# A change to a kernel

A Trainium2 kernel in raw Bass. Each change is traced through the code before it is run; then its result is given, and at the end why.

## The inputs

From the reference program:

~~~python
kernel_name = 'mk_metaformer_d1_conv_nchw512_r4_11ce72'
~~~

The reference program's inputs, by name, type and shape:

~~~text
x: float32 [4, 128, 16, 16]
L0_conv_gamma: float32 [128]
L0_conv_beta: float32 [128]
L0_conv_Wqkv: float32 [384, 128]
L0_conv_bqkv: float32 [384]
L0_conv_Wproj: float32 [128, 128]
L0_conv_bproj: float32 [128]
L0_ffn_qidx: int32 [128, 128]
L0_ffn_scales: float32 [1024]
L0_ffn_W: float32 [128, 128]
~~~

## The kernel

This version passes the check below.

~~~python
from contextlib import ExitStack
import concourse.bass as bass
from concourse import mybir
ALU = mybir.AluOpType
ACT = mybir.ActivationFunctionType
AX_X = mybir.AxisListType.X
F32 = mybir.dt.float32
I32 = mybir.dt.int32
NF4 = [-1.0, -0.6961928009986877, -0.5250730514526367, -0.39491748809814453, -0.28444138169288635,
       -0.18477343022823334, -0.09105003625154495, 0.0, 0.07958029955625534, 0.16093020141124725,
       0.24611230194568634, 0.33791524171829224, 0.44070982933044434, 0.5626170039176941,
       0.7229568362236023, 1.0]
NF4_BLOCK = 16
EPS_CHANNEL = 1e-6
EPS_ATTN = 1e-5
EPS_FFN = 1e-5
def metaformer_kernel(nc, x, gamma, beta, wqkv, bqkv, wproj, bproj, qidx, scales, wffn, out):
    B, C, HH, WW = x.shape
    T = HH * WW
    NH = 8
    D = C // NH
    P = 128
    NT = T // P
    GH = 4
    R = P // GH
    NG = NH // GH
    NGRP = B * NG
    NB = B * NH
    NJ = T // R
    NE = 12
    L = B - 1
    assert C == P and NT == 2 and D == 16 and T == 256 and R == 2 * D and B == 4
    MROW = (D, 0)
    x_v = x.rearrange("b c h w -> b c (h w)")
    out_v = out.rearrange("b c h w -> b c (h w)")
    col = lambda v: v.rearrange("(c a) -> c a", a=1)
    with ExitStack() as ctx:
        def sb(name, shape, dt=F32):
            return ctx.enter_context(nc.sbuf_tensor(name, shape, dt))
        def pb(name, shape):
            return ctx.enter_context(nc.psum_tensor(name, shape, F32))
        def sem(name):
            return ctx.enter_context(nc.semaphore(name))
        xs = sb("xs", [P, B, T])
        xb = sb("xb", [P, B, T])
        ident, cmat, avg = sb("ident", [P, P]), sb("cmat", [P, P]), sb("avg", [P, P])
        gcol, bcol, bpcol = sb("gcol", [P, 1]), sb("bcol", [P, 1]), sb("bpcol", [P, 1])
        braw, bsum = sb("braw", [P, 3]), sb("bsum", [P, 3])
        mask, ones = sb("mask", [P, NG]), sb("ones", [P, NG])
        bpv = sb("bpv", [P, 1])
        Q, K, V = range(3)
        bqk = sb("bqk", [P, 2, NG])
        wqkv_n = sb("wqkv_n", [P, 3, C])
        wproj_n, wffn_n = sb("wproj_n", [P, C]), sb("wffn_n", [P, C])
        wqk_t = sb("wqk_t", [P, 2, C])
        wv_t = sb("wv_t", [P, C])
        wx_t = sb("wx_t", [P, 2, C])
        wproj_t, wffn_t = wx_t[:, 0, :], wx_t[:, 1, :]
        qidx_i, qidx_f = sb("qidx_i", [P, C], I32), sb("qidx_f", [P, C])
        scale_s = sb("scale_s", [P, C // NF4_BLOCK])
        pick = sb("pick", [P, len(NF4), C])
        lora_s = sb("lora_s", [P, C // NF4_BLOCK, NF4_BLOCK])
        w2_t, w2c_t = sb("w2_t", [P, C]), sb("w2c_t", [P, C])
        wl_t = sb("wl_t", [P, 2, C])
        eps1, eps2 = sb("eps1", [P, 1]), sb("eps2", [P, 1])
        sq1, ln1v, rs1 = sb("sq1", [P, B, T]), sb("ln1v", [P, B, T]), sb("rs1", [P, B, T])
        tc = sb("tc", [P, B, T])
        qt = sb("qt", [P, B, NG, T])
        kt = sb("kt", [P, B, NG, T])
        vp = sb("vp", [P, B, NT, NH, R])
        mx = sb("mx", [P, NB, NT])
        ex = sb("ex", [P, NE, NT, T])
        ob = sb("ob", [P, B, NG, NJ, R])
        rden = sb("rden", [P, B, NJ, NG])
        on = sb("on", [P, B, NJ, NG, D])
        ot = sb("ot", [P, B, T])
        x1c = sb("x1c", [P, B, T])
        sq2, ln2v, rs2 = sb("sq2", [P, B, T]), sb("ln2v", [P, B, T]), sb("rs2", [P, B, T])
        cen = sb("cen", [P, T])
        fr = sb("fr", [P, B, T])
        res = sb("res", [P, B, T])
        S0, S1, S2, E0, E1, OB, MA, MB = (pb(n, [P, 2 * T]) for n in ("S0", "S1", "S2", "E0", "E1", "OB", "MA", "MB"))
        x_in = [sem(f"x_in{b}") for b in range(B)]
        wqkv_in, affine_in, braw_in = sem("wqkv_in"), sem("affine_in"), sem("braw_in")
        wproj_in, wffn_in, nf4_in, bproj_in = sem("wproj_in"), sem("wffn_in"), sem("nf4_in"), sem("bproj_in")
        fill_ok, ident_ok, cmat_ok, eps_ok = sem("fill_ok"), sem("ident_ok"), sem("cmat_ok"), sem("eps_ok")
        vones_ok, mask_ok, bsum_ok, bqk_ok = sem("vones_ok"), sem("mask_ok"), sem("bsum_ok"), sem("bqk_ok")
        pe_bb, pe_bpv, bpv_ok, xb_ok = sem("pe_bb"), sem("pe_bpv"), sem("bpv_ok"), sem("xb_ok")
        nf4_step, lora_ok = sem("nf4_step"), sem("lora_ok")
        pe_w, wqk_ok, wv_ok, pe_w2, w2_ok, pe_wx, wx_ok = (
            sem(n) for n in ("pe_w", "wqk_ok", "wv_ok", "pe_w2", "w2_ok", "pe_wx", "wx_ok"))
        pe_w2c, w2c_ok, pe_wl, wl_ok = (sem(n) for n in ("pe_w2c", "w2c_ok", "pe_wl", "wl_ok"))
        pe_c1, sq1_ok, pe_v1, ln1_ok, rs1_ok, tc_ok = (
            sem(n) for n in ("pe_c1", "sq1_ok", "pe_v1", "ln1_ok", "rs1_ok", "tc_ok"))
        pe_k, pe_q, k_ok, k1_ok, q_ok, pe_v, v_ok = (
            sem(n) for n in ("pe_k", "pe_q", "k_ok", "k1_ok", "q_ok", "pe_v", "v_ok"))
        pe_max, max_ok = sem("pe_max"), sem("max_ok")
        m_in = [sem(f"m_in{g}") for g in range(NGRP)]
        pe_s, ex_ok, pe_av, ob_ok = sem("pe_s"), sem("ex_ok"), sem("pe_av"), sem("ob_ok")
        rden_ok, on_ok, ot_ok = sem("rden_ok"), sem("on_ok"), sem("ot_ok")
        pe_x1, x1_ok, pe_c2, sq2_ok, pe_v2, ln2_ok, rs2_ok = (
            sem(n) for n in ("pe_x1", "x1_ok", "pe_c2", "sq2_ok", "pe_v2", "ln2_ok", "rs2_ok"))
        pe_f, fr_ok, res_ok, stored = (sem(n) for n in ("pe_f", "fr_ok", "res_ok", "stored"))
        cen_ok, late_sq = sem("cen_ok"), sem("late_sq")
        (last_ex, last_av, last_ob, last_rden, last_on, last_ot, last_c2, last_sq, last_v2, last_ln, last_rs,
         last_x1, last_x1c, last_f, last_fr, last_res) = (sem("last_" + n) for n in (
             "ex", "av", "ob", "rden", "on", "ot", "c2", "sq", "v2", "ln", "rs", "x1", "x1c", "f", "fr", "res"))
        UNITS = (NB - 2 * GH) // 2
        FIRST_LATE = NB - 2 * GH
        def max_heads(u):
            return (2 * GH + 2 * u, 2 * GH + 2 * u + 1)
        def exp_heads(u):
            g, r = divmod(u, 2)
            return (GH * g + 2, GH * g + 3) if r == 0 else (GH * g, GH * g + 1)
        EXP_ORDER = [v for u in range(UNITS) for v in exp_heads(u)] + list(range(FIRST_LATE, NB))
        EXP_AT = {v: n for n, v in enumerate(EXP_ORDER)}
        def max_bank(v):
            return (S0, S1, S2, OB)[v % GH] if v < 2 * GH else (S0, S1, S2)[(v - 2 * GH) % 3]
        def max_before(v):
            return v - GH if v < 2 * GH + 3 else v - 3
        def exp_bank(n):
            return (E0, E1)[n % 2] if n < FIRST_LATE else (S0, E0, E1, S1, S2, S0, E0, E1)[n - FIRST_LATE]
        CENTER1, VAR1 = (None, None, None, 0), (None, None, None, 1)
        KQ, VAL = (None, None, 1, 3), (None, 2, 4, 9)
        DIVIDE, PROJ = (5, 8), (6, 9)
        CENTER2, VAR2, GATE = (7, 10), (8, 11), (9,)
        W2, W2C, WL = 5, 7, 11
        LATE_G, LATE_B = NGRP - 3, L - 1
        def av_at(u):
            g, r = divmod(u - 2, 2)
            return g if r == 0 and 0 <= g < LATE_G else None
        def due(units, u):
            return units.index(u) if u in units else None
        def front(b):
            return (E0, E1, E0, OB)[b]
        LA, LX, LG = (OB, E0), (S1, S2), (S0, E1)
        def x1_bank(b):
            return S1 if b == LATE_B else MB
        block = ctx.enter_context(nc.Block())
        @block.sync
        def _(sp):
            sp.dma_start(xs[:, 0, :], x_v[0]).then_inc(x_in[0], 16)
            sp.dma_start(wqkv_n[:, :, :], wqkv.rearrange("(a p) c -> p a c", p=P)).then_inc(wqkv_in, 16)
            sp.dma_start(xs[:, 1, :], x_v[1]).then_inc(x_in[1], 16)
            with nc.allow_non_contiguous_dma(reason="small vectors, one element per partition"):
                for part in (Q, K, V):
                    sp.dma_start(braw[:, part:part + 1],
                                 bqkv.rearrange("(h p d a) -> p h d a", h=NH, p=3, a=1)[part]).then_inc(braw_in, 16)
            sp.dma_start(xs[:, 2, :], x_v[2]).then_inc(x_in[2], 16)
            sp.dma_start(wproj_n[:, :], wproj).then_inc(wproj_in, 16)
            sp.dma_start(wffn_n[:, :], wffn).then_inc(wffn_in, 16)
            sp.dma_start(qidx_i[:, :], qidx).then_inc(nf4_in, 16)
            sp.dma_start(scale_s[:, :], scales.rearrange("(o j) -> o j", o=P)).then_inc(nf4_in, 16)
            sp.dma_start(xs[:, 3, :], x_v[3]).then_inc(x_in[3], 16)
            with nc.allow_non_contiguous_dma(reason="the maxima, one element per partition, into rows"):
                for v in range(NB):
                    g, i = divmod(v, GH)
                    b, gi = divmod(g, NG)
                    row = R * i + MROW[gi]
                    sp.wait_ge(max_ok, v + 1)
                    sp.dma_start(qt[row:row + 1, b, gi, :], mx[:, v, :]).then_inc(m_in[g], 16)
            for b in range(L):
                sp.wait_ge(res_ok, b + 1)
                sp.dma_start(out_v[b], res[:, b, :]).then_inc(stored, 16)
            for t in range(NT):
                sp.wait_ge(last_res, t + 1)
                sp.dma_start(out_v[L][:, t * P:(t + 1) * P], res[:, L, t * P:(t + 1) * P]).then_inc(stored, 16)
            sp.wait_ge(stored, 16 * (L + NT))
        @block.gpsimd
        def _(pool):
            pool.wait_ge(fill_ok, 1)
            pool.affine_select(out=cmat[:, :], in_=cmat[:, :], compare_op=ALU.not_equal, fill=1.0 - 1.0 / C, base=0,
                               pattern=[[-1, P]], channel_multiplier=1).then_inc(cmat_ok, 1)
            pool.wait_ge(fill_ok, 2)
            pool.affine_select(out=ident[:, :], in_=ident[:, :], compare_op=ALU.not_equal, fill=1.0, base=0,
                               pattern=[[-1, P]], channel_multiplier=1).then_inc(ident_ok, 1)
            with nc.allow_non_contiguous_dma(reason="small vectors, one element per partition"):
                pool.dma_start(bpcol[:, :], col(bproj)).then_inc(bproj_in, 16)
            pool.memset(vp[:, :, :, :, D:R].rearrange("p b t h r -> p (b t h) r"), 1.0).then_inc(vones_ok, 1)
            pool.wait_ge(nf4_in, 32)
            pool.tensor_copy(qidx_f[:, :], qidx_i[:, :]).then_inc(nf4_step, 1)
            pool.wait_ge(nf4_step, 1)
            for k, value in enumerate(NF4):
                pool.tensor_scalar(pick[:, k, :], qidx_f[:, :], float(k), value, ALU.is_equal, ALU.mult).then_inc(nf4_step, 1)
            pool.wait_ge(bpv_ok, 1)
            for b in range(B):
                pool.wait_ge(x_in[b], 16)
                pool.tensor_scalar(xb[:, b, :], xs[:, b, :], bpv[:, 0:1], None, ALU.add).then_inc(xb_ok, 1)
            n, half = 1 + len(NF4), len(NF4) // 2
            while half:
                pool.wait_ge(nf4_step, n)
                pool.tensor_tensor(pick[:, 0:half, :], pick[:, 0:half, :], pick[:, half:2 * half, :], ALU.add).then_inc(nf4_step, 1)
                n, half = n + 1, half // 2
            pool.wait_ge(nf4_step, n)
            pool.tensor_tensor(lora_s[:, :, :], pick[:, 0, :].rearrange("o (j k) -> o j k", k=NF4_BLOCK),
                               scale_s[:, :].unsqueeze(2).to_broadcast([P, C // NF4_BLOCK, NF4_BLOCK]),
                               ALU.mult).then_inc(lora_ok, 1)
            for b in range(L):
                pool.wait_ge(fr_ok, b + 1)
                pool.tensor_tensor(res[:, b, :], fr[:, b, :], x1c[:, b, :], ALU.add).then_inc(res_ok, 1)
        @block.scalar
        def _(act):
            act.preload_act_table_set("natural_log_exp_and_others")
            with nc.allow_non_contiguous_dma(reason="small vectors, one element per partition"):
                act.dma_start(gcol[:, :], col(gamma)).then_inc(affine_in, 16)
                act.dma_start(bcol[:, :], col(beta)).then_inc(affine_in, 16)
            act.wait_ge(eps_ok, 2)
            def square1(b):
                act.wait_ge(pe_c1, b + 1)
                act.activation(sq1[:, b, :], front(b)[:, 0:T], ACT.Square).then_inc(sq1_ok, 1)
            def rstd1(b):
                act.wait_ge(pe_v1, b + 1)
                act.activation(ln1v[:, b, :], front(b)[:, T:2 * T], ACT.Ln, bias=eps1[:, 0:1], scale=1.0 + EPS_ATTN).then_inc(ln1_ok, 1)
                act.wait_ge(ln1_ok, b + 1)
                act.activation(rs1[:, b, :], ln1v[:, b, :], ACT.Exp, scale=-0.5).then_inc(rs1_ok, 1)
            def keep_q(b):
                act.wait_ge(pe_q, b + 1)
                for gi in range(NG):
                    act.activation(qt[:, b, gi, :], MA[:, T:2 * T], ACT.Identity, bias=bqk[:, Q, gi:gi + 1],
                                   scale=mask[:, gi:gi + 1]).then_inc(q_ok, 1)
            def keep_k1():
                act.wait_ge(pe_k, 2)
                for gi in range(NG):
                    act.activation(kt[:, 1, gi, :], MB[:, 0:T], ACT.Identity, bias=bqk[:, K, gi:gi + 1],
                                   scale=mask[:, gi:gi + 1]).then_inc(k1_ok, 1)
            def keep_v(b):
                act.wait_ge(pe_v, b + 1)
                if b == 0:
                    act.wait_ge(vones_ok, 1)
                act.activation(vp[:, b, :, :, 0:D].rearrange("p t h d -> p (t h) d"),
                               MA[:, 0:T].rearrange("p (x d) -> p x d", d=D), ACT.Copy).then_inc(v_ok, 1)
            def exponential(v):
                n = EXP_AT[v]
                act.wait_ge(pe_s, n + 1)
                if v >= NE:
                    act.wait_ge(pe_av, (v - NE) // GH + 1)
                act.activation(ex[:, v % NE, :, :].rearrange("p t q -> p (t q)"), exp_bank(n)[:, :], ACT.Exp,
                               scale=float(D) ** -0.5).then_inc(ex_ok, 1)
            def exponential_half(v, h):
                n = EXP_AT[v]
                act.wait_ge(pe_s, n + 1)
                act.wait_ge(pe_av, (v - NE) // GH + 1)
                act.activation(ex[:, v % NE, :, h * P:(h + 1) * P],
                               exp_bank(n)[:, :].rearrange("p (t q) -> p t q", t=NT)[:, :, h * P:(h + 1) * P], ACT.Exp,
                               scale=float(D) ** -0.5).then_inc(last_ex, 1)
            def square2(b):
                act.wait_ge(pe_c2, b + 1)
                act.activation(sq2[:, b, :], MA[:, 0:T], ACT.Square).then_inc(sq2_ok, 1)
            def rstd2(b):
                act.wait_ge(pe_v2, b + 1)
                act.activation(ln2v[:, b, :], MA[:, T:2 * T], ACT.Ln, bias=eps2[:, 0:1]).then_inc(ln2_ok, 1)
                act.wait_ge(ln2_ok, b + 1)
                act.activation(rs2[:, b, :], ln2v[:, b, :], ACT.Exp, scale=-0.5).then_inc(rs2_ok, 1)
            square1(0)
            rstd1(0)
            square1(1)
            rstd1(1)
            act.wait_ge(bqk_ok, 2)
            keep_q(0)
            square1(2)
            rstd1(2)
            keep_q(1)
            keep_k1()
            act.wait_ge(pe_wx, 1)
            act.activation(wx_t[:, :, :].rearrange("c a o -> c (a o)"), E1[:, 0:T], ACT.Copy).then_inc(wx_ok, 1)
            keep_v(0)
            act.wait_ge(pe_bpv, 1)
            act.wait_ge(bproj_in, 16)
            act.activation(bpv[:, :], MA[:, 0:1], ACT.Identity, bias=bpcol[:, 0:1]).then_inc(bpv_ok, 1)
            for u in range(UNITS):
                for v in exp_heads(u):
                    exponential(v)
                b = due(VAL, u)
                if b is not None:
                    keep_v(b)
                b = due(CENTER1, u)
                if b is not None:
                    square1(b)
                b = due(VAR1, u)
                if b is not None:
                    rstd1(b)
                b = due(KQ, u)
                if b is not None:
                    keep_q(b)
                b = due(CENTER2, u)
                if b is not None:
                    square2(b)
                b = due(VAR2, u)
                if b is not None:
                    rstd2(b)
            for v in range(FIRST_LATE, FIRST_LATE + GH):
                exponential(v)
            for h in range(NT):
                for v in range(FIRST_LATE + GH, NB):
                    exponential_half(v, h)
            rstd2(2)
            def last_square(t):
                act.wait_ge(last_c2, t + 1)
                act.activation(sq2[:, L, t * P:(t + 1) * P], LX[t][:, 0:P], ACT.Square).then_inc(last_sq, 1)
            def last_log(t):
                act.wait_ge(last_v2, t + 1)
                act.activation(ln2v[:, L, t * P:(t + 1) * P], LX[t][:, T:T + P], ACT.Ln, bias=eps2[:, 0:1]).then_inc(last_ln, 1)
            def last_rstd(t):
                act.wait_ge(last_ln, t + 1)
                act.activation(rs2[:, L, t * P:(t + 1) * P], ln2v[:, L, t * P:(t + 1) * P], ACT.Exp, scale=-0.5).then_inc(last_rs, 1)
            last_square(0)
            last_log(0)
            last_square(1)
            last_rstd(0)
            last_log(1)
            last_rstd(1)
        @block.vector
        def _(dve):
            dve.memset(cmat[:, :], -1.0 / C).then_inc(fill_ok, 1)
            dve.memset(ident[:, :], 0.0).then_inc(fill_ok, 1)
            dve.memset(avg[:, :], 1.0 / C).then_inc(fill_ok, 1)
            dve.memset(eps1[:, :], EPS_ATTN * EPS_CHANNEL).then_inc(eps_ok, 1)
            dve.memset(eps2[:, :], EPS_FFN).then_inc(eps_ok, 1)
            dve.wait_ge(ident_ok, 1)
            dve.tensor_reduce(mask[:, :], ident[:, :].rearrange("p (i g d) -> p g i d", i=GH, g=NG), mybir.AxisListType.XY,
                              ALU.add).then_inc(mask_ok, 1)
            for gi in range(NG):
                dve.tensor_reduce(ones[:, gi:gi + 1], ident[:, MROW[gi]:P:R], AX_X, ALU.add).then_inc(mask_ok, 1)
            wt = S2[:, 0:3 * C].rearrange("c (h p d) -> c p h d", h=NH, p=3)
            dve.wait_ge(pe_w, 1)
            for part in (K, Q):
                dve.tensor_copy(wqk_t[:, part, :].rearrange("c (h d) -> c h d", d=D), wt[:, part]).then_inc(wqk_ok, 1)
            dve.tensor_copy(wv_t[:, :].rearrange("c (h d) -> c h d", d=D), wt[:, V]).then_inc(wv_ok, 1)
            def scale1(b):
                dve.wait_ge(rs1_ok, b + 1)
                if b == 0:
                    dve.wait_ge(affine_in, 32)
                dve.scalar_tensor_tensor(tc[:, b, :], front(b)[:, 0:T], gcol[:, 0:1], rs1[:, b, :],
                                         ALU.mult, ALU.mult).then_inc(tc_ok, 1)
            def keep_k(b):
                dve.wait_ge(pe_k, b + 1)
                for gi in range(NG):
                    dve.tensor_scalar(kt[:, b, gi, :], MB[:, 0:T], mask[:, gi:gi + 1], bqk[:, K, gi:gi + 1],
                                      ALU.mult, ALU.add).then_inc(k_ok, 1)
            def maximum(v):
                dve.wait_ge(pe_max, v + 1)
                dve.tensor_reduce(mx[:, v, :], max_bank(v)[:, :].rearrange("p (t k) -> p t k", t=NT),
                                  AX_X, ALU.max, negate=True).then_inc(max_ok, 1)
            def turn_o(g):
                b, gi = divmod(g, NG)
                dve.wait_ge(pe_av, g + 1)
                dve.transpose(ob[:, b, gi, :, :].rearrange("p j e -> p (j e)"),
                              OB[:, gi * T:(gi + 1) * T]).then_inc(ob_ok, 1)
            def divide(b):
                dve.wait_ge(ob_ok, NG * (b + 1))
                dve.reciprocal(rden[:, b, :, :], ob[:, b, :, :, D].rearrange("p g j -> p j g")).then_inc(rden_ok, 1)
                dve.wait_ge(rden_ok, b + 1)
                dve.tensor_tensor(on[:, b, :, :, :], ob[:, b, :, :, 0:D].rearrange("p g j d -> p j g d"),
                                  rden[:, b, :, :].unsqueeze(3).to_broadcast([P, NJ, NG, D]), ALU.mult).then_inc(on_ok, 1)
                dve.wait_ge(on_ok, b + 1)
                dve.transpose(ot[:, b, :], on[:, b, :, :, :].rearrange("p j g d -> p (j g d)")).then_inc(ot_ok, 1)
            def keep_x1(b):
                dve.wait_ge(pe_x1, b + 1)
                dve.wait_ge(xb_ok, b + 1)
                dve.tensor_tensor(x1c[:, b, :], x1_bank(b)[:, 0:T], xb[:, b, :], ALU.add).then_inc(x1_ok, 1)
            def scale2(b):
                dve.wait_ge(pe_f, b + 1)
                dve.wait_ge(rs2_ok, b + 1)
                dve.tensor_tensor(fr[:, b, :], MB[:, T:2 * T], rs2[:, b, :], ALU.mult).then_inc(fr_ok, 1)
            scale1(0)
            dve.wait_ge(pe_bb, 1)
            dve.wait_ge(braw_in, 48)
            dve.tensor_tensor(bsum[:, :], MB[:, 0:3], braw[:, :], ALU.add).then_inc(bsum_ok, 1)
            dve.wait_ge(bsum_ok, 1)
            dve.wait_ge(mask_ok, 3)
            dve.tensor_scalar(bqk[:, Q, :], mask[:, :], bsum[:, Q:Q + 1], None, ALU.mult).then_inc(bqk_ok, 1)
            dve.scalar_tensor_tensor(bqk[:, K, :], mask[:, :], bsum[:, K:K + 1], ones[:, :], ALU.mult, ALU.add).then_inc(bqk_ok, 1)
            dve.wait_ge(bqk_ok, 2)
            keep_k(0)
            scale1(1)
            for v in range(GH):
                maximum(v)
            scale1(2)
            for v in range(GH, 2 * GH):
                maximum(v)
            for u in range(UNITS):
                for v in max_heads(u):
                    maximum(v)
                b = due(KQ, u)
                if b is not None:
                    keep_k(b)
                b = due(VAR1, u)
                if b is not None:
                    scale1(b)
                g = av_at(u)
                if g is not None:
                    turn_o(g)
                if u == W2:
                    dve.wait_ge(pe_w2, 1)
                    dve.tensor_copy(w2_t[:, :], OB[:, 0:C]).then_inc(w2_ok, 1)
                b = due(DIVIDE, u)
                if b is not None:
                    divide(b)
                b = due(GATE, u)
                if b is not None:
                    scale2(b)
                b = due(PROJ, u)
                if b is not None:
                    keep_x1(b)
                if u == W2C:
                    dve.wait_ge(pe_w2c, 1)
                    dve.tensor_copy(w2c_t[:, :], OB[:, 0:C]).then_inc(w2c_ok, 1)
            dve.wait_ge(pe_wl, 1)
            dve.tensor_copy(wl_t[:, :, :].rearrange("c a o -> c (a o)"), OB[:, 0:T]).then_inc(wl_ok, 1)
            turn_o(LATE_G)
            divide(LATE_B)
            scale2(1)
            keep_x1(LATE_B)
            turn_o(LATE_G + 1)
            dve.wait_ge(pe_c2, LATE_B + 1)
            dve.tensor_copy(cen[:, :], MA[:, 0:T]).then_inc(cen_ok, 1)
            dve.wait_ge(cen_ok, 1)
            dve.tensor_tensor(sq2[:, LATE_B, :], cen[:, :], cen[:, :], ALU.mult).then_inc(late_sq, 1)
            H = NJ // NT
            for t in range(NT):
                j = slice(t * H, (t + 1) * H)
                dve.wait_ge(last_av, t + 1)
                dve.transpose(ob[:, L, 1, j, :].rearrange("p j e -> p (j e)"),
                              LA[t][:, 0:P]).then_inc(last_ob, 1)
                dve.wait_ge(last_ob, t + 1)
                dve.wait_ge(ob_ok, NGRP - 1)
                dve.reciprocal(rden[:, L, j, :], ob[:, L, :, j, D].rearrange("p g j -> p j g")).then_inc(last_rden, 1)
                dve.wait_ge(last_rden, t + 1)
                dve.tensor_tensor(on[:, L, j, :, :], ob[:, L, :, j, 0:D].rearrange("p g j d -> p j g d"),
                                  rden[:, L, j, :].unsqueeze(3).to_broadcast([P, H, NG, D]), ALU.mult).then_inc(last_on, 1)
                dve.wait_ge(last_on, t + 1)
                dve.transpose(ot[:, L, t * P:(t + 1) * P], on[:, L, j, :, :].rearrange("p j g d -> p (j g d)")).then_inc(last_ot, 1)
            scale2(2)
            for t in range(NT):
                dve.wait_ge(last_x1, t + 1)
                dve.tensor_tensor(x1c[:, L, t * P:(t + 1) * P], LG[t][:, 0:P], xb[:, L, t * P:(t + 1) * P],
                                  ALU.add).then_inc(last_x1c, 1)
                dve.wait_ge(last_f, t + 1)
                dve.wait_ge(last_rs, t + 1)
                dve.tensor_tensor(fr[:, L, t * P:(t + 1) * P], LG[t][:, T:T + P], rs2[:, L, t * P:(t + 1) * P],
                                  ALU.mult).then_inc(last_fr, 1)
                dve.wait_ge(last_fr, t + 1)
                dve.wait_ge(last_x1c, t + 1)
                dve.tensor_tensor(res[:, L, t * P:(t + 1) * P], fr[:, L, t * P:(t + 1) * P], x1c[:, L, t * P:(t + 1) * P],
                                  ALU.add).then_inc(last_res, 1)
        @block.tensor
        def _(pe):
            free = {}
            def take(bank, sem_, value):
                if bank.name in free:
                    pe.wait_ge(*free[bank.name])
                free[bank.name] = (sem_, value)
            def turn(dst, src):
                return pe.transpose(dst, src, ident[:, :])
            def keep_warm(n, dst):
                for _ in range(n):
                    turn(dst, ident[:, :])
            def center1(b):
                pe.wait_ge(x_in[b], 16)
                if b == L:
                    pe.wait_ge(max_ok, 2 * GH)
                take(front(b), tc_ok, b + 1)
                pe.matmul(front(b)[:, 0:T], cmat[:, :], xs[:, b, :], start=True, stop=True).then_inc(pe_c1, 1)
            def var1(b):
                pe.wait_ge(sq1_ok, b + 1)
                pe.matmul(front(b)[:, T:2 * T], avg[:, :], sq1[:, b, :], start=True, stop=True).then_inc(pe_v1, 1)
            def project_k(b):
                pe.wait_ge(tc_ok, b + 1)
                if b == 1:
                    take(MB, k1_ok, NG)
                else:
                    take(MB, k_ok, NG * max(b, 1))
                pe.matmul(MB[:, 0:T], wqk_t[:, K, :], tc[:, b, :], start=True, stop=True).then_inc(pe_k, 1)
            def project_q(b):
                take(MA, q_ok, NG * (b + 1))
                pe.matmul(MA[:, T:2 * T], wqk_t[:, Q, :], tc[:, b, :], start=True, stop=True).then_inc(pe_q, 1)
            def values_of(b):
                take(MA, v_ok, b + 1)
                for t in range(NT):
                    last = pe.matmul(MA[:, t * C:(t + 1) * C], tc[:, b, t * P:(t + 1) * P],
                                     wv_t[:, :], start=True, stop=True)
                last.then_inc(pe_v, 1)
            def score_max(v, t):
                g, i = divmod(v, GH)
                b, gi = divmod(g, NG)
                r, n = R * i, (D, R)[gi]
                if t == 0:
                    if v >= GH:
                        pe.wait_ge(max_ok, max_before(v) + 1)
                    if i == 0:
                        if b == 1:
                            pe.wait_ge(k1_ok, gi + 1)
                        else:
                            pe.wait_ge(k_ok, NG * max(b - 1, 0) + gi + 1)
                        pe.wait_ge(q_ok, g + 1)
                last = pe.matmul(max_bank(v)[:, t * T:(t + 1) * T], qt[r:r + n, b, gi, t:T:NT], kt[r:r + n, b, gi, :],
                                 start=True, stop=True)
                if t == NT - 1:
                    last.then_inc(pe_max, 1)
            def score_exp(v, t):
                g, i = divmod(v, GH)
                b, gi = divmod(g, NG)
                r, n = R * i, (D + 1, R)[gi]
                at = EXP_AT[v]
                if t == 0:
                    if at % GH == 0:
                        pe.wait_ge(m_in[g], 16 * GH)
                    if at == 0:
                        pe.wait_ge(tc_ok, 3)
                    elif at == 1:
                        pe.wait_ge(wx_ok, 1)
                    elif at < FIRST_LATE:
                        pe.wait_ge(ex_ok, at - 1)
                    elif at == FIRST_LATE:
                        pe.wait_ge(max_ok, NB - 2)
                    elif at < FIRST_LATE + 3:
                        pe.wait_ge(ex_ok, at - 2)
                    elif at < FIRST_LATE + 5:
                        pe.wait_ge(max_ok, NB + at - FIRST_LATE - 4)
                    else:
                        pe.wait_ge(ex_ok, at - 4)
                last = pe.matmul(exp_bank(at)[:, t * T:(t + 1) * T], kt[r:r + n, b, gi, t * P:(t + 1) * P],
                                 qt[r:r + n, b, gi, :], start=True, stop=True)
                if t == NT - 1:
                    last.then_inc(pe_s, 1)
            def weigh(g):
                b, gi = divmod(g, NG)
                pe.wait_ge(ex_ok, GH * (g + 1))
                pe.wait_ge(v_ok, b + 1)
                take(OB, ob_ok, g + 1)
                for t in range(NT):
                    for i in range(GH):
                        last = pe.matmul(OB[R * i:R * i + R, gi * T:(gi + 1) * T], vp[:, b, t, NG * i + gi, :],
                                         ex[:, (GH * g + i) % NE, t, :], start=(t == 0), stop=(t == NT - 1))
                last.then_inc(pe_av, 1)
            def weigh_last(h):
                q = slice(h * P, (h + 1) * P)
                pe.wait_ge(last_ex, GH * (h + 1))
                for t in range(NT):
                    for i in range(GH):
                        last = pe.matmul(LA[h][R * i:R * i + R, 0:P], vp[:, L, t, NG * i + 1, :],
                                         ex[:, (NB - GH + i) % NE, t, q], start=(t == 0), stop=(t == NT - 1))
                last.then_inc(last_av, 1)
            def project_o(b):
                pe.wait_ge(ot_ok, b + 1)
                if b == LATE_B:
                    pe.wait_ge(ex_ok, FIRST_LATE + GH)
                take(x1_bank(b), x1_ok, b + 1)
                pe.matmul(x1_bank(b)[:, 0:T], wproj_t, ot[:, b, :], start=True, stop=True).then_inc(pe_x1, 1)
            def center2(b):
                pe.wait_ge(x1_ok, b + 1)
                take(MA, *((late_sq, 1) if b == LATE_B else (sq2_ok, b + 1)))
                pe.matmul(MA[:, 0:T], cmat[:, :], x1c[:, b, :], start=True, stop=True).then_inc(pe_c2, 1)
            def var2(b):
                if b == LATE_B:
                    pe.wait_ge(late_sq, 1)
                else:
                    pe.wait_ge(sq2_ok, b + 1)
                take(MA, rs2_ok, b + 1)
                pe.matmul(MA[:, T:2 * T], avg[:, :], sq2[:, b, :], start=True, stop=True).then_inc(pe_v2, 1)
            def feed(b):
                take(MB, fr_ok, b + 1)
                pe.matmul(MB[:, T:2 * T], w2c_t[:, :], x1c[:, b, :], start=True, stop=True).then_inc(pe_f, 1)
            pe.wait_ge(cmat_ok, 1)
            pe.wait_ge(fill_ok, 3)
            pe.wait_ge(ident_ok, 1)
            keep_warm(9, S0[:, 0:P])
            center1(0)
            pe.wait_ge(wqkv_in, 16)
            take(S2, wv_ok, 1)
            for a in range(3):
                last = turn(S2[:, a * C:(a + 1) * C], wqkv_n[:, a, :])
            last.then_inc(pe_w, 1)
            var1(0)
            center1(1)
            keep_warm(4, S0[:, 0:P])
            pe.wait_ge(affine_in, 32)
            pe.wait_ge(wqk_ok, 2)
            pe.wait_ge(wv_ok, 1)
            take(MB, bsum_ok, 1)
            pe.matmul(MB[:, 0:1], wqk_t[:, Q, :], bcol[:, :], start=True, stop=True)
            pe.matmul(MB[:, 1:2], wqk_t[:, K, :], bcol[:, :], start=True, stop=True)
            pe.matmul(MB[:, 2:3], wv_t[:, :], bcol[:, :],
                      start=True, stop=True).then_inc(pe_bb, 1)
            var1(1)
            keep_warm(4, S0[:, 0:P])
            project_k(0)
            project_q(0)
            center1(2)
            for t in range(NT):
                for v in range(GH):
                    score_max(v, t)
            var1(2)
            project_k(1)
            project_q(1)
            pe.wait_ge(wproj_in, 16)
            pe.wait_ge(wffn_in, 16)
            take(E1, wx_ok, 1)
            turn(E1[:, 0:C], wproj_n[:, :])
            turn(E1[:, C:2 * C], wffn_n[:, :]).then_inc(pe_wx, 1)
            for t in range(NT):
                for v in (4, 5):
                    score_max(v, t)
            values_of(0)
            for t in range(NT):
                for v in (6, 7):
                    score_max(v, t)
            pe.wait_ge(wx_ok, 1)
            take(MA, bpv_ok, 1)
            pe.matmul(MA[:, 0:1], wproj_t, bsum[:, V:V + 1], start=True, stop=True).then_inc(pe_bpv, 1)
            for u in range(UNITS):
                for t in range(NT):
                    for v in max_heads(u):
                        score_max(v, t)
                    for v in exp_heads(u):
                        score_exp(v, t)
                g = av_at(u)
                if g is not None:
                    weigh(g)
                b = due(VAL, u)
                if b is not None:
                    values_of(b)
                b = due(CENTER1, u)
                if b is not None:
                    center1(b)
                b = due(VAR1, u)
                if b is not None:
                    var1(b)
                b = due(KQ, u)
                if b is not None:
                    project_k(b)
                    project_q(b)
                b = due(GATE, u)
                if b is not None:
                    feed(b)
                b = due(PROJ, u)
                if b is not None:
                    project_o(b)
                b = due(CENTER2, u)
                if b is not None:
                    center2(b)
                b = due(VAR2, u)
                if b is not None:
                    var2(b)
                if u == W2:
                    pe.wait_ge(lora_ok, 1)
                    take(OB, w2_ok, 1)
                    pe.matmul(OB[:, 0:C], lora_s[:, :, :].rearrange("o j k -> o (j k)"), wffn_t,
                              start=True, stop=True).then_inc(pe_w2, 1)
                if u == W2C:
                    pe.wait_ge(w2_ok, 1)
                    take(OB, w2c_ok, 1)
                    pe.matmul(OB[:, 0:C], cmat[:, :], w2_t[:, :], start=True, stop=True).then_inc(pe_w2c, 1)
                if u == WL:
                    pe.wait_ge(w2c_ok, 1)
                    take(OB, wl_ok, 1)
                    pe.matmul(OB[:, 0:C], wproj_n[:, :], cmat[:, :], start=True, stop=True)
                    pe.matmul(OB[:, C:2 * C], wproj_n[:, :], w2c_t[:, :], start=True, stop=True).then_inc(pe_wl, 1)
            for t in range(NT):
                for v in range(FIRST_LATE, FIRST_LATE + GH):
                    score_exp(v, t)
            weigh(LATE_G)
            feed(1)
            for t in range(NT):
                for v in range(FIRST_LATE + GH, NB):
                    score_exp(v, t)
            project_o(LATE_B)
            weigh(LATE_G + 1)
            center2(LATE_B)
            pe.wait_ge(xb_ok, B)
            take(OB, last_res, NT)
            feed(LATE_B)
            pe.wait_ge(ob_ok, NGRP - 1)
            weigh_last(0)
            var2(LATE_B)
            weigh_last(1)
            for t in range(NT):
                pe.matmul(LX[t][:, 0:P], cmat[:, :], xb[:, L, t * P:(t + 1) * P], start=True, stop=False)
            def last_center(t):
                pe.wait_ge(last_ot, t + 1)
                pe.matmul(LX[t][:, 0:P], wl_t[:, 0, :], ot[:, L, t * P:(t + 1) * P], start=False, stop=True).then_inc(last_c2, 1)
            def last_var(t):
                pe.wait_ge(last_sq, t + 1)
                pe.matmul(LX[t][:, T:T + P], avg[:, :], sq2[:, L, t * P:(t + 1) * P], start=True, stop=True).then_inc(last_v2, 1)
            def last_feed(t):
                pe.matmul(LG[t][:, T:T + P], wl_t[:, 1, :], ot[:, L, t * P:(t + 1) * P], start=False, stop=True).then_inc(last_f, 1)
            def last_project(t):
                pe.matmul(LG[t][:, 0:P], wproj_t, ot[:, L, t * P:(t + 1) * P], start=True, stop=True).then_inc(last_x1, 1)
            pe.wait_ge(wl_ok, 1)
            last_center(0)
            for t in range(NT):
                pe.matmul(LG[t][:, T:T + P], w2c_t[:, :], xb[:, L, t * P:(t + 1) * P], start=True, stop=False)
            last_var(0)
            last_center(1)
            last_feed(0)
            last_project(0)
            last_var(1)
            last_feed(1)
            last_project(1)
_INS = ['x', 'L0_conv_gamma', 'L0_conv_beta', 'L0_conv_Wqkv', 'L0_conv_bqkv', 'L0_conv_Wproj', 'L0_conv_bproj',
        'L0_ffn_qidx', 'L0_ffn_scales', 'L0_ffn_W']
def kernel(**inputs):
    import numpy as _np
    import concourse.bacc as _bacc
    from concourse import mybir as _mybir
    from concourse.bass_utils import run_bass_kernel_spmd as _run
    nc = _bacc.Bacc("TRN2", target_bir_lowering=False, num_devices=1)
    arrays, args = {}, []
    for name in _INS:
        a = _np.ascontiguousarray(inputs[name])
        arrays[f"in_{name}_dram"] = a
        args.append(nc.dram_tensor(f"in_{name}_dram", a.shape, _mybir.dt.from_np(a.dtype), kind="ExternalInput").ap())
    shape = inputs['x'].shape
    out = nc.dram_tensor("out_0_dram", shape, _mybir.dt.float32, kind="ExternalOutput").ap()
    metaformer_kernel(nc, *args, out)
    r = _run(nc, [arrays], core_ids=[0])
    return r.results[0]["out_0_dram"]
~~~

## The check

Each version is built for the chip and then run in the instruction-level simulator with its race detector on. The run must end, and the outputs must be finite and agree with the reference within bounds. A version can fail by a data race, a semaphore race, a deadlock, NaN or inf, wrong values, a read of memory that it has not written, or a refusal by the build. The simulator fills memory that was never written with NaN and refuses most reads of bytes that still belong to an earlier tile.

## Change 1, to the kernel above

~~~diff
--- before.py
+++ after.py
@@ -76,7 +76,6 @@
         ot = sb("ot", [P, B, T])
         x1c = sb("x1c", [P, B, T])
         sq2, ln2v, rs2 = sb("sq2", [P, B, T]), sb("ln2v", [P, B, T]), sb("rs2", [P, B, T])
-        cen = sb("cen", [P, T])
         fr = sb("fr", [P, B, T])
         res = sb("res", [P, B, T])
         S0, S1, S2, E0, E1, OB, MA, MB = (pb(n, [P, 2 * T]) for n in ("S0", "S1", "S2", "E0", "E1", "OB", "MA", "MB"))
@@ -101,7 +100,6 @@
         pe_x1, x1_ok, pe_c2, sq2_ok, pe_v2, ln2_ok, rs2_ok = (
             sem(n) for n in ("pe_x1", "x1_ok", "pe_c2", "sq2_ok", "pe_v2", "ln2_ok", "rs2_ok"))
         pe_f, fr_ok, res_ok, stored = (sem(n) for n in ("pe_f", "fr_ok", "res_ok", "stored"))
-        cen_ok, late_sq = sem("cen_ok"), sem("late_sq")
         (last_ex, last_av, last_ob, last_rden, last_on, last_ot, last_c2, last_sq, last_v2, last_ln, last_rs,
          last_x1, last_x1c, last_f, last_fr, last_res) = (sem("last_" + n) for n in (
              "ex", "av", "ob", "rden", "on", "ot", "c2", "sq", "v2", "ln", "rs", "x1", "x1c", "f", "fr", "res"))
@@ -133,7 +131,7 @@
             return units.index(u) if u in units else None
         def front(b):
             return (E0, E1, E0, OB)[b]
-        LA, LX, LG = (OB, E0), (S1, S2), (S0, E1)
+        LA, LX, LG = (S1, E0), (OB, S2), (S0, E1)
         def x1_bank(b):
             return S1 if b == LATE_B else MB
         block = ctx.enter_context(nc.Block())
@@ -293,7 +291,7 @@
             for h in range(NT):
                 for v in range(FIRST_LATE + GH, NB):
                     exponential_half(v, h)
-            rstd2(2)
+            square2(2)
             def last_square(t):
                 act.wait_ge(last_c2, t + 1)
                 act.activation(sq2[:, L, t * P:(t + 1) * P], LX[t][:, 0:P], ACT.Square).then_inc(last_sq, 1)
@@ -303,9 +301,10 @@
             def last_rstd(t):
                 act.wait_ge(last_ln, t + 1)
                 act.activation(rs2[:, L, t * P:(t + 1) * P], ln2v[:, L, t * P:(t + 1) * P], ACT.Exp, scale=-0.5).then_inc(last_rs, 1)
+            rstd2(2)
             last_square(0)
+            last_square(1)
             last_log(0)
-            last_square(1)
             last_rstd(0)
             last_log(1)
             last_rstd(1)
@@ -412,10 +411,6 @@
             scale2(1)
             keep_x1(LATE_B)
             turn_o(LATE_G + 1)
-            dve.wait_ge(pe_c2, LATE_B + 1)
-            dve.tensor_copy(cen[:, :], MA[:, 0:T]).then_inc(cen_ok, 1)
-            dve.wait_ge(cen_ok, 1)
-            dve.tensor_tensor(sq2[:, LATE_B, :], cen[:, :], cen[:, :], ALU.mult).then_inc(late_sq, 1)
             H = NJ // NT
             for t in range(NT):
                 j = slice(t * H, (t + 1) * H)
@@ -549,13 +544,10 @@
                 pe.matmul(x1_bank(b)[:, 0:T], wproj_t, ot[:, b, :], start=True, stop=True).then_inc(pe_x1, 1)
             def center2(b):
                 pe.wait_ge(x1_ok, b + 1)
-                take(MA, *((late_sq, 1) if b == LATE_B else (sq2_ok, b + 1)))
+                take(MA, sq2_ok, b + 1)
                 pe.matmul(MA[:, 0:T], cmat[:, :], x1c[:, b, :], start=True, stop=True).then_inc(pe_c2, 1)
             def var2(b):
-                if b == LATE_B:
-                    pe.wait_ge(late_sq, 1)
-                else:
-                    pe.wait_ge(sq2_ok, b + 1)
+                pe.wait_ge(sq2_ok, b + 1)
                 take(MA, rs2_ok, b + 1)
                 pe.matmul(MA[:, T:2 * T], avg[:, :], sq2[:, b, :], start=True, stop=True).then_inc(pe_v2, 1)
             def feed(b):
@@ -666,16 +658,15 @@
                     score_exp(v, t)
             project_o(LATE_B)
             weigh(LATE_G + 1)
+            pe.wait_ge(x1_ok, LATE_B + 1)
+            weigh_last(0)
             center2(LATE_B)
             pe.wait_ge(xb_ok, B)
             take(OB, last_res, NT)
-            feed(LATE_B)
-            pe.wait_ge(ob_ok, NGRP - 1)
-            weigh_last(0)
+            pe.matmul(LX[0][:, 0:P], cmat[:, :], xb[:, L, 0:P], start=True, stop=False)
+            weigh_last(1)
             var2(LATE_B)
-            weigh_last(1)
-            for t in range(NT):
-                pe.matmul(LX[t][:, 0:P], cmat[:, :], xb[:, L, t * P:(t + 1) * P], start=True, stop=False)
+            pe.matmul(LX[1][:, 0:P], cmat[:, :], xb[:, L, P:T], start=True, stop=False)
             def last_center(t):
                 pe.wait_ge(last_ot, t + 1)
                 pe.matmul(LX[t][:, 0:P], wl_t[:, 0, :], ot[:, L, t * P:(t + 1) * P], start=False, stop=True).then_inc(last_c2, 1)
@@ -688,10 +679,11 @@
                 pe.matmul(LG[t][:, 0:P], wproj_t, ot[:, L, t * P:(t + 1) * P], start=True, stop=True).then_inc(last_x1, 1)
             pe.wait_ge(wl_ok, 1)
             last_center(0)
-            for t in range(NT):
-                pe.matmul(LG[t][:, T:T + P], w2c_t[:, :], xb[:, L, t * P:(t + 1) * P], start=True, stop=False)
+            feed(LATE_B)
+            pe.matmul(LG[0][:, T:T + P], w2c_t[:, :], xb[:, L, 0:P], start=True, stop=False)
+            last_center(1)
             last_var(0)
-            last_center(1)
+            pe.matmul(LG[1][:, T:T + P], w2c_t[:, :], xb[:, L, P:T], start=True, stop=False)
             last_feed(0)
             last_project(0)
             last_var(1)
~~~

### Trace

1. The diff, hunk by hunk.
 - SBUF tensor `cen` is removed.
 - Semaphores `cen_ok` and `late_sq` are removed.
 - `LA, LX, LG` change from `(OB, E0), (S1, S2), (S0, E1)` to `(S1, E0), (OB, S2), (S0, E1)`: S1 and OB swap roles.
 - ACT: `square2(2)` replaces `rstd2(2)` after the half exponentials. `rstd2(2)` moves below the nested defs, and `last_square(1)` now precedes `last_log(0)`.
 - DVE: the copy of MA into `cen` and its square, with their waits, go.
 - PE: `center2` and `var2` use `sq2_ok` for every b.
 - PE tail: an `x1_ok` wait is added, `weigh_last(0)` comes before `center2(2)`, and the `ob_ok` wait is dropped. The LX seeds are split around `weigh_last(1)` and `var2`.
 - PE end: `feed(2)` comes after `last_center(0)`, the LG seeds are split, and `last_center(1)` precedes `last_var(0)`.

2. Constants: NB=32, NGRP=8, UNITS=12, FIRST_LATE=24, L=3, LATE_B=2, LATE_G=5. Exp banks for n=24..31 are S0, E0, E1, S1, S2, S0, E0, E1. Remaining references to `cen`, `cen_ok` and `late_sq`: the only users were the DVE block, `center2` and `var2`, and all are rewritten. No name is left dangling.

3. Is S1 free when `weigh_last(0)` writes `LA[0][R*i:R*i+R, 0:P]`? Its earlier users are head 27 (n=27) and then `project_o(2)`. `project_o(2)` waits `ex_ok` >= 28, which covers the ACT read of n=27, and writes S1[:, 0:256]. DVE `keep_x1(2)` reads it and raises `x1_ok` to 3. The new line `pe.wait_ge(x1_ok, LATE_B + 1)` waits for 3. That wait closes both the overwrite and the bank collision. After it, S1 is touched only by the DVE transpose for t=0, behind `last_av` >= 1, and PE never writes S1 again.

4. `weigh_last(0)` operands: `last_ex` >= 4 covers the h=0 halves of heads 28..31, slots 28%12..31%12 = 4..7. Those halves waited `pe_av` >= 5, after `weigh(4)` had read slots 4..7. `vp[:, 3]` is covered by `v_ok` >= 4 in `weigh(6)`. The four column groups lie in separate quadrants, so each `start=True` at t=0 clears only its own quadrant's bits, as the Trainium skill's PSUM page measures. This step closes.

5. Is OB free for the seed `LX[0][:, 0:P]`? `weigh(6)` wrote OB[:, 0:256] and left `free["OB"] = (ob_ok, 7)`. `take(OB, last_res, NT)` therefore issues a wait for `ob_ok` >= 7 before the seed. The count: `turn_o(5)` gives 6 and `turn_o(6)` gives 7. The removed explicit wait had the same value (NGRP-1 = 7), so `take` replaces it. `weigh_last(0)`, now ahead of that wait, does not touch OB. The value `(last_res, 2)` stored by that `take` is never consumed, since no later `take(OB)` exists.

6. `weigh_last(1)` writes E0 after `last_ex` >= 8. That count needs all eight half exponentials, including both reads of E0 (n=30). By the same wait S2 (n=28), S0 (n=29) and E1 (n=31) are free. The S2 seed, the S0 seed and the E1 seed all come after it in PE order. The early OB seed, placed before it, needs none of these banks.

7. MA. `center2(2)` does `take(MA, sq2_ok, 3)`, waiting on the entry left by `var2(1)`, `rs2_ok` >= 2, so ACT has read the old variance. ACT `square2(2)` waits `pe_c2` >= 3 and writes `sq2[:, 2, :]`, raising `sq2_ok` from 2 to 3. `var2(2)` waits `sq2_ok` >= 3 and only then writes MA[:, 256:512], so ACT is no longer reading that bank. `rstd2(2)` waits `pe_v2` >= 3, and its `ln2_ok` count is 3. The square reads one PSUM operand on ACT, the form already used for b=0 and 1. DVE no longer touches MA here.

8. MB. `feed(2)` waits through `take` on `(fr_ok, 2)` from `feed(1)`. `scale2(1)` on DVE raises it before the last loop. `keep_x1(2)` uses S1, not MB. `scale2(2)` waits `pe_f` >= 3 and `rs2_ok` >= 3, both met by the new code. Moving `feed(2)` later is safe only if DVE does not need it before `last_ot`. `scale2(2)` is after the t loop, so `last_ot` reaches 2 without it.

9. Accumulation groups. Does some `start=True` clear an open group's bits?
 - OB: the seed opens columns 0..127. Until `last_center(0)` with `start=False`, the PE writes E0, MA and S2 only. `last_var(0)` starts OB[:, 256:384] after that group is finished.
 - S2: the seed comes after `var2(2)`. Before `last_center(1)` the writes go to OB, MB and S0. `last_var(1)` comes later.
 - S0: the seed at columns 256..383, then S2, OB and E1 writes, then `last_feed(0)` adds. `last_project(0)` starts S0[:, 0:128] afterwards.
 - E1: seed, then OB-free work in S0, then `last_var(1)` in S2, then `last_feed(1)` and `last_project(1)`.
 No open group loses its bits.

10. Collisions in the tail. `last_var(0)` writes OB after `last_sq` >= 1, so the ACT read of OB is done. `last_log(0)` reads OB behind `last_v2` >= 1, with no later PE write. `last_square(1)` reads S2 behind `last_c2` >= 2, and `last_var(1)` writes S2 behind `last_sq` >= 2. DVE first reads S0 behind `last_x1` >= 1, which follows `last_feed(0)`; MATMULs complete in program order on TensorE, per the Trainium skill's TensorE page. E1 follows the same pattern with value 2.

11. Deadlock question, all three streams by hand.
 - PE needs `x1_ok` 3: DVE `keep_x1(2)` needs `pe_x1` 3, issued before `weigh(6)`.
 - PE needs `last_ex` 4: the ACT halves need `pe_s` up to 32, already issued, and `pe_av` 5.
 - PE `center2(2)` issues; ACT finishes `last_ex` 8 before `square2(2)`, so `weigh_last(1)` does not depend on the square. `var2(2)` then gets `sq2_ok` 3.
 - `last_center(0)` needs `last_ot` 1, from DVE after `last_av` 1. `last_center(1)` needs `last_ot` 2, from `last_av` 2, already issued.
 - ACT: `rstd2(2)`, `last_square(0)`, then `last_square(1)` needs `last_c2` 2. PE issues `last_center(1)` before `last_var(0)`, which waits only for `last_sq` 1. `last_log(0)` then gets `last_v2` 1.
 - `last_var(1)` needs `last_sq` 2, raised before `last_log(0)`. `last_log(1)` follows.
 - DVE's end loop needs `last_x1` 1, `last_f` 1 and `last_rs` 1, all reachable.
 There is no cycle.

12. Semaphore producers: `sq2_ok`, `last_sq`, `last_ln` and `last_rs` are raised by ACT alone, in order. `last_c2` and `last_v2` are raised by PE alone. The same-engine read of `ln2v` by `last_rstd` keeps its `last_ln` wait. `last_log(0)` and `last_log(1)` write disjoint halves.

13. Forecast: every moved access has an ordering wait, and the arithmetic is unchanged, with a square on ACT in place of copy and multiply. The riskiest new access is the `weigh_last(0)` write into S1, which had just held the late projection. It closes on `pe.wait_ge(x1_ok, LATE_B + 1)`. Next is the OB seed, closed by the `ob_ok` >= 7 wait inside `take(OB, last_res, NT)`. A pass is expected.

Verdict before the run: it passes the check (chance of passing: 94 in 100).

### Result

The version passed the check. It also gave the right result on a Trainium2 chip.

## Why change 1 passed

A near version failed with a data race:

~~~text
PsumBankConflict: PSUM bank conflict (core 0): PE WRITE(S2) and the earlier Activation READ(S2) both use PSUM bank 2, partitions 0-31, and nothing orders them: the earlier instruction is Activation instruction #69 and engine PE is only synchronized with Activation instructions through #68.
Prior Instruction I-353 : ACT Activation wait:S[pe_av]>=5 out=[dt.float32@ex_set+2176:[[6144, 128], [256, 2], [1, 128]]] in=[dt.float32@S2_set+128:[[512, 128], [256, 2], [1, 128]], 0, 0.25, 0] func=ActivationFunctionType.Exp  update:S[last_ex]++1
[cut]
~~~

From that version to this one (the hunks that bear on the fault; 5 others are left out):

~~~diff
--- before.py
+++ after.py
@@ -665,8 +664,8 @@
             pe.wait_ge(xb_ok, B)
             take(OB, last_res, NT)
-            for t in range(NT):
-                pe.matmul(LX[t][:, 0:P], cmat[:, :], xb[:, L, t * P:(t + 1) * P], start=True, stop=False)
+            pe.matmul(LX[0][:, 0:P], cmat[:, :], xb[:, L, 0:P], start=True, stop=False)
             weigh_last(1)
             var2(LATE_B)
+            pe.matmul(LX[1][:, 0:P], cmat[:, :], xb[:, L, P:T], start=True, stop=False)
             def last_center(t):
                 pe.wait_ge(last_ot, t + 1)
~~~

The easiest place to break is the seed of `LX[1]`, which is bank S2. S2 holds the scores of head 28, and ACT reads it twice, once per half, in `exponential_half`. The h=0 reads bring `last_ex` to 4 and the h=1 reads bring it to 8.

`weigh_last(0)` waits only for `last_ex` >= 4. `weigh_last(1)` waits for 8. The passing version writes `pe.matmul(LX[1][:, 0:P], cmat[:, :], xb[:, L, P:T], start=True, stop=False)` after `weigh_last(1)`, so both reads of S2 are over.

The near version seeded both LX banks in one loop before `weigh_last(1)`. Its message names the PE write of S2 against Activation #69, which reads `S2_set+128` and updates `last_ex`. That is the h=1 half of head 28. PE was synchronized through #68, likely head 31's h=0 half, the fourth increment.

The rule comes from the message, and the Trainium skill's PSUM page agrees: two engines must be ordered per bank and quadrant, whatever the columns.

`LX[0]`, which is OB, may be seeded early. No half exponential reads it, and `take(OB, last_res, NT)` waits for `ob_ok` >= 7.

The trace in hindsight. The forecast was right. Step 6 decided it: `weigh_last(1)` waits for `last_ex` >= 8, and the S2, S0 and E1 seeds follow it, while the early OB seed needs none of those banks. The near version's message confirms that this placement is what protects S2. Step 13 ranked the S1 write and the OB seed as riskiest, while the near run broke at S2, which step 6 had already closed. The counts recheck: `ob_ok` 7, `pe_av` 5, `sq2_ok` 3, ex slots 4 to 7. The pass settles the deadlock walk of step 11 and the open groups of step 9.

To carry over. When a PE write that opens an accumulation group is moved across a wait, check for its bank that the last read by another engine, here the second half exponential of S2, is covered by a semaphore count already waited for, even if the columns differ.
